# A change to a kernel

A Trainium2 kernel in raw Bass. Each change is traced through the code before it is run; then its result is given, and at the end why.

## The inputs

From the reference program:

~~~python
kernel_name = 'mk_seq_postln_d1_jaxref_r4_87d275'
~~~

The reference program's inputs, by name, type and shape:

~~~text
L0_attn_u: float32 [2, 2048, 512]
L0_attn_W_in: float32 [2184, 512]
L0_attn_conv_w: float32 [1152, 4]
L0_attn_conv_b: float32 [1152]
L0_attn_dt_bias: float32 [8]
L0_attn_A_log: float32 [8]
L0_attn_D: float32 [8]
L0_attn_norm_w: float32 [1024]
L0_attn_W_out: float32 [512, 1024]
L0_ffn_W_up: float32 [2048, 512]
L0_ffn_W_gate: float32 [2048, 512]
L0_ffn_W_down: float32 [512, 2048]
~~~

## The kernel

This version passes the check below. Parts that the changes do not touch are left out, as marked.

~~~python
from contextlib import ExitStack
import concourse.bass as bass
from concourse import mybir
F32 = mybir.dt.float32
F16 = mybir.dt.float16
ALU = mybir.AluOpType
ACT = mybir.ActivationFunctionType
AX = mybir.AxisListType
P = 128
D = 512
NB = 8
T = 512
C = T // P
H = 8
N = 64
KD = D // P
# ... lines 17 to 19 left out
COL_DT = COL_CB + 2 * N
WCOL = COL_DT + H
FW = KF * D
QW = FW // NB // 2
SU = 16.0
SW = 64.0
SY = 64.0
SX = 64.0
INV = 1.0 / (SU * SW)
XS = SY / (2.0 * SU * SW)
EPS = 1e-5
EPS_Q = 1e-8
ULP = 2.0 ** -23
BIG = 3
TILES = 2 * H + 1
SLOTS = 10
# ... lines 36 to 43 stand in the diff
    eng.wait_ge(sem, value)
def wait_apart(eng, sem, value, passed):
    wait(eng, sem, value)
    if not isinstance(value, int):
        eng.sem_inc(passed, 1)
def is_at(t, value):
    return isinstance(t, int) and t == value
def tile_bank(n, j):
    if is_at(n, 0):
        return j % BIG, j // BIG
# ... lines 54 to 59 stand in the diff
    return 2 * h + 1 if h < CB_AT else TILES - 1
def tile_column(j):
    return j * P if j < 2 * CB_AT else COL_CB if j == 2 * CB_AT else (j - 1) * P
def conv_weights(i):
    return i if i < CB_AT else H if i == CB_AT else CB_AT
def silu_count(n, i):
    return n * 10 + (i + 1 if i < CB_AT else i + 2)
def chunk_bank(n, c):
    g = 2 * TILES + c - (TILES if is_at(n, NB - 1) else 0)
    return g % BIG, n * 7 + g // BIG
def chunk_count(n, c):
    return n * 21 + (2 * TILES + c + 1 - (TILES if is_at(n, NB - 1) else 0))
def build(nc, a, out):
    with ExitStack() as ctx:
        keep = {
            "cum_dram": nc.dram_tensor("cum_dram", [2, C, H, P], F32, kind="Internal").ap(),
            "tern_dram": nc.dram_tensor("tern_dram", [3, NB, P, 2 * QW], F16, kind="Internal").ap(),
            "x1_dram": nc.dram_tensor("x1_dram", [NB, C, P, D], F32, kind="Internal").ap(),
            "weights": ctx.enter_context(nc.sbuf_tensor("weights", [P, 2 * KD * WCOL], F16)),
            "ident": ctx.enter_context(nc.sbuf_tensor("ident", [P, P], F32)),
            "ffn_scale": ctx.enter_context(nc.sbuf_tensor("ffn_scale", [P, 3], F32)),
            "exponent": ctx.enter_context(nc.sbuf_tensor("exponent", [P, C], F32)),
            "conv_buf": ctx.enter_context(nc.sbuf_tensor("conv_buf", [P, 2 * (4 + T) + 2 * T], F32)),
            "xin_in": ctx.enter_context(nc.semaphore("xin_in")),
            "tern_in": [ctx.enter_context(nc.semaphore(f"tern_in{w}")) for w in range(3)],
        }
        keep["passed"] = {e: ctx.enter_context(nc.semaphore(f"passed_{e}")) for e in ("sp", "pe", "pool", "dve")}
        stage_a(nc, a, keep)
        stage_b(nc, keep, out)
def stage_a(nc, a, keep):
    cum_dram, tern_dram, x1_dram = keep["cum_dram"], keep["tern_dram"], keep["x1_dram"]
    weights, ident, ffn_scale, exponent = keep["weights"], keep["ident"], keep["ffn_scale"], keep["exponent"]
    passed = keep["passed"]
    with ExitStack() as ctx:
        def sb(name, shape, dt=F32):
            return ctx.enter_context(nc.sbuf_tensor(name, shape, dt))
        def sem(name):
            return ctx.enter_context(nc.semaphore(name))
        def bank(name):
            return ctx.enter_context(nc.psum_tensor(name, [P, 512], F32))
        w_in = weights[:, :].rearrange("p (s k e) -> p s k e", s=2, k=KD)
        w_out = sb("w_out", [P, 2, H, D], F16)
# ... lines 102 to 109 left out
        a_log = sb("a_log", [P, H])
        a_pos = sb("a_pos", [P, H])
# ... lines 112 to 114 left out
        norm_s = sb("norm_s", [P, H])
        raw = sb("raw", [P, 2, 2048])
        y_hi, y_lo = (raw[:, k, :].bitcast(F16).rearrange("p (h t) -> p h t", h=H) for k in range(2))
        raw_q = sb("raw_q", [P, 2, QW])
        abs_sum = sb("abs_sum", [P, 3, 4])
# ... lines 120 to 125 left out
        u_raw = conv_buf[:, 0:KD * T]
        pre = conv_buf[:, 0:2 * (4 + T)].rearrange("p (b t) -> p b t", b=2)
        acc = conv_buf[:, 2 * (4 + T):].rearrange("p (b t) -> p b t", b=2)
        u_hi = sb("u_hi", [P, KD * T], F16)
        u_lo = sb("u_lo", [P, KD * T], F16)
# ... lines 131 to 139 left out
        cum_b = sb("cum_b", [P, H, C, P])
# ... lines 141 to 158 left out
        u_tok = sb("u_tok", [P, 2, D])
        res = sb("res", [P, 2, D])
# ... lines 161 to 163 left out
        rstd = sb("rstd", [P, 2])
        ms = sb("ms", [P, C])
        rms = sb("rms", [P, C])
        ring = [bank(f"ring{k}") for k in range(BIG)]
        p_turn, p_st, p_y, p_misc, p_ssq = (bank(x) for x in ("p_turn", "p_st", "p_y", "p_misc", "p_ssq"))
        consts_in = sem("consts_in")
        raw_in = [sem(f"raw_in{k}") for k in range(2)]
        rawq_in = [sem(f"rawq_in{k}") for k in range(2)]
        u_in = sem("u_in")
        utok_in = [sem(f"utok_in{k}") for k in range(2)]
        cumt_out = sem("cumt_out")
        cumb_in = [sem(f"cumb_in{h}") for h in range(H)]
        x1_out = [sem(f"x1_out{k}") for k in range(2)]
        tern_out = [sem(f"tern_out{k}") for k in range(2)]
        made = sem("made")
        consts_ok = sem("consts_ok")
# ... lines 180 to 186 stand in the diff
        tneg_ok = sem("tneg_ok")
        tern_ok = sem("tern_ok")
        u_hi_ok = sem("u_hi_ok")
        u_lo_ok = sem("u_lo_ok")
        big_full = sem("big_full")
        big_free = [sem(f"big_free{k}") for k in range(BIG)]
        halo_ok = sem("halo_ok")
        tap_ok = sem("tap_ok")
        th_ok = sem("th_ok")
        silu_ok = sem("silu_ok")
        thz_ok = sem("thz_ok")
        misc_full = sem("misc_full")
        misc_free = sem("misc_free")
        dt_v = sem("dt_v")
        dt_a = sem("dt_a")
        cum_ok = sem("cum_ok")
# ... lines 203 to 216 left out
        yg_ok = sem("yg_ok")
        yhi_ok = sem("yhi_ok")
        ylo_ok = sem("ylo_ok")
        sq_ok = sem("sq_ok")
        sqsum_ok = sem("sqsum_ok")
        ssq_full = sem("ssq_full")
        ms_ok = sem("ms_ok")
        rms_ok = sem("rms_ok")
        stat_ok = sem("stat_ok")
        mv_ok = sem("mv_ok")
        var_ok = sem("var_ok")
        rstd_ok = sem("rstd_ok")
        x1_ok = sem("x1_ok")
        def raw_piece(m):
            if m < N_IN:
                c0, w = PIECES[m]
# ... lines 233 to 241 stand in the diff
            return raw_in[m % 2], 16 * (m // 2 + 1)
        def run_steps(eng, step):
            step(0, 0)
            with eng.Fori(0, (NB - 2) // 2) as i:
                step(i * 2 + 1, 1)
                step(i * 2 + 2, 0)
            step(NB - 1, 1)
            step(NB, 0)
        block = ctx.enter_context(nc.Block())
        @block.sync
# ... lines 252 to 262 stand in the diff
                wait_apart(sp, misc_free, n * 3 + 2, passed["sp"])
                sp.dma_start(cum_dram[par].rearrange("c h p -> (c h) p"), cum_t[:, :]).then_inc(cumt_out, 16)
                sp.wait_ge(cumt_out, n * 16 + 16)
            def load_cum(n, par, h):
                wait_apart(sp, seg_ok, n * H + (h + 1 - H), passed["sp"])
                wait_apart(sp, grow_ok, n * H + (h + 1 - H), passed["sp"])
                src = cum_dram[par, :, h, :].rearrange("(o c) p -> o c p", o=1).broadcast_to([P, C, P])
                sp.dma_start(cum_b[:, h, :, :], src).then_inc(cumb_in[h], 16)
            def store_x1(n, c):
                wait_apart(sp, x1_ok, n * C + (c + 1), passed["sp"])
                sp.dma_start(x1_dram[n, c], res[:, c % 2, :]).then_inc(x1_out[c % 2], 16)
            def load_utok(n, c):
                wait_apart(sp, stat_ok, n * C + (c - 1), passed["sp"])
# ... lines 276 to 292 stand in the diff
                        wait_apart(sp, silu_ok, t * 10 + 10, passed["sp"])
                        sp.dma_start(u_raw, a["u_t"][t + 1]).then_inc(u_in, 16)
                    if s == 0 and not is_at(t, 0):
                        load_utok(t - 1, 2)
                        load_utok(t - 1, 3)
                        store_x1(t - 1, 0)
                        store_x1(t - 1, 1)
                    if s == 1 and not is_at(t, 0):
                        store_x1(t - 1, 2)
                        store_x1(t - 1, 3)
                    if is_at(t, NB):
                        continue
                    if s == 2:
                        load_utok(t, 0)
                        load_utok(t, 1)
                    if s <= 5:
                        wait_apart(sp, tern_ok, t * 6 + (s - 1), passed["sp"])
                        sp.dma_start(raw_q[:, s % 2, :],
                                     a["w_ffn"][s // 2, t, :, (s % 2) * QW:(s % 2 + 1) * QW]).then_inc(rawq_in[s % 2], 16)
                    if 3 <= s <= 8:
                        k = s - 3
                        wait_apart(sp, tern_ok, t * 6 + (k + 1), passed["sp"])
                        sp.dma_start(tern_dram[k // 2, t, :, (k % 2) * QW:(k % 2 + 1) * QW],
                                     tern[:, k % 2, :]).then_inc(tern_out[k % 2], 16)
                    if is_at(t, NB - 1):
                        if s == 9:
                            sp.wait_ge(silu_ok, NB * 10)
                            sp.dma_start(conv_buf[:, 0:C * D].rearrange("p (c d) -> p c d", c=C),
# ... lines 321 to 339 left out
        def _(pe):
            def dt_proj(n):
                pe.wait_ge(u_lo_ok, n + 1)
                if is_at(n, 0):
                    pe.wait_ge(w_lo_ok, 1)
                wait(pe, misc_free, n * 3)
                for c in range(C):
                    i = 0
                    for us, ws in ((u_hi, 0), (u_lo, 0), (u_hi, 1)):
                        for k in range(KD):
                            mm = pe.matmul(p_misc[:, c * H:(c + 1) * H], us[:, k * T + c * P:k * T + (c + 1) * P],
                                           w_in[:, ws, k, COL_DT:COL_DT + H], start=(i == 0), stop=(i == 3 * KD - 1))
# ... lines 352 to 360 left out
                pe.transpose(p_misc[0:C * H, 0:P], cum[:, par, :, :].rearrange("p c h -> p (c h)"),
                             ident[:, :]).then_inc(misc_full, 1)
            def tile(n, j):
                b, used = tile_bank(n, j)
                wait(pe, big_free[b], used)
                col = tile_column(j)
                if is_at(n, 0) and col % 512 == 0 and col < COL_CB:
                    pe.wait_ge(w_lo_ok, col // 512 + 2)
                i = 0
                for k in range(KD):
                    for us, ws in ((u_hi, 0), (u_lo, 0), (u_hi, 1)):
                        mm = pe.matmul(ring[b][:, :], w_in[:, ws, k, col:col + P], us[:, k * T:(k + 1) * T],
                                       start=(i == 0), stop=(i == 3 * KD - 1))
                        i += 1
                mm.then_inc(big_full, 1)
            def chunk_out(n, c):
# ... lines 377 to 387 stand in the diff
                        i += 1
                mm.then_inc(big_full, 1)
            def cb(t):
                pe.wait_ge(silu_ok, t * 10 + 10)
                pe.wait_ge(misc_free, t * 3 + 2)
                for c in range(C):
                    mm = pe.matmul(p_misc[:, c * P:(c + 1) * P], b_ch[:, c * P:(c + 1) * P],
                                   c_ch[:, c * P:(c + 1) * P], start=True, stop=True)
                mm.then_inc(misc_full, 1)
            def turn_b(t):
                wait_apart(pe, turn_free, t * 9, passed["pe"])
                for c in range(C):
                    mm = pe.transpose(p_turn[:, c * N:(c + 1) * N], b_ch[:, c * P:(c + 1) * P], ident[0:N, 0:N])
                mm.then_inc(turn_full, 1)
            def turn_x(t, h):
                pe.wait_ge(turn_free, t * 9 + (h + 1))
# ... lines 404 to 459 left out
                        tile(t + 1, tile_of_conv(s - 2 if s < 9 else QC - 1))
                        tile(t + 1, tile_of_z(s - 2))
                    if s == 8 and more:
                        tile(t + 1, tile_of_conv(CB_AT))
                    if s == 5 and more:
                        cum_proj(t + 1)
                    if s == 6 and more:
                        cum_turn(t + 1, 1 - par)
                    if s < H:
                        states(t, s)
                    if 1 <= s <= H:
                        outputs(t, s - 1)
                    if s < H - 1:
                        turn_x(t, s + 1)
            run_steps(pe, step)
        @block.scalar
# ... lines 476 to 498 stand in the diff
                    act.wait_ge(big_full, tile_count(n - 1, TILES - 1))
                act.activation(u_hi[:, :], u_raw, ACT.Copy, scale=SU).then_inc(u_hi_ok, 1)
            def conv_in(n, par, i):
                j = tile_of_conv(i)
                q = conv_weights(i)
                b, used = tile_bank(n, j)
                v = n * QC + i
                buf = (par + i) % 2
                act.wait_ge(big_full, tile_count(n, j))
                wait(act, tap_ok, v * 3 - 3)
                wait(act, silu_ok, silu_count(n, i - 2))
                act.activation(pre[:, buf, 3:3 + T], ring[b][:, :], ACT.Copy, scale=INV)
                act.activation(acc[:, buf, :], ring[b][:, :], ACT.Identity, bias=tap_bias[:, q:q + 1],
                               scale=tap3[:, q:q + 1]).then_inc(big_free[b], 1)
            def conv_tanh(n, par, i):
# ... lines 514 to 516 left out
                act.activation(th[:, buf, :], acc[:, buf, :], ACT.Tanh,
                               scale=1.0 if i == CB_AT else 1.0 / XS).then_inc(th_ok, 1)
            def z_tanh(n, h):
                b, _ = tile_bank(n, tile_of_z(h))
# ... lines 521 to 524 left out
                act.activation(thz[:, h % 2, :], ring[b][:, :], ACT.Tanh, scale=0.5 * INV).then_inc(thz_ok, 1)
            def dt_exp(n):
                act.wait_ge(dt_v, n * DT_V + 2)
                act.activation(dt_e[:, :, :], dt_n[:, :, :], ACT.Exp).then_inc(dt_a, 1)
# ... lines 529 to 531 left out
            def decay(n, par):
                act.wait_ge(misc_free, n * 3 + 1)
                act.activation(dec[:, par, :, :], darg[:, :, :], ACT.Exp).then_inc(dec_ok, 1)
            def exps(t, par, h):
# ... lines 536 to 538 left out
                wait(act, y_full, t * H + (h - 1))
                for c in range(C):
                    ins = act.activation(seg[:, h % 2, c, :], cum_b[:, h, c, :], ACT.Relu,
                                         bias=cum[:, par, c, h:h + 1], scale=-1.0)
                ins.then_inc(seg_ok, 1)
                act.activation(grow[:, h % 2, :, :], cum_b[0:N, h, :, :], ACT.Exp).then_inc(grow_ok, 1)
                act.wait_ge(seg_ok, t * H + (h + 1))
                act.activation(seg[:, h % 2, :, :], seg[:, h % 2, :, :], ACT.Exp, scale=-1.0).then_inc(e_ok, 1)
            def gated(t, h):
                act.wait_ge(yg_ok, t * H + (h + 1))
                if h == 0 and not is_at(t, 0):
                    act.wait_ge(big_full, chunk_count(t - 1, C - 1))
                act.activation(y_hi[:, h, :], yg[:, :], ACT.Copy).then_inc(yhi_ok, 1)
                if h == 0:
                    wait(act, ssq_full, t)
                    act.activation(sq_sum[:, :], yg[:, :], ACT.Square, scale=1.0 / SY).then_inc(sq_ok, 1)
# ... lines 555 to 565 stand in the diff
            act.wait_ge(consts_ok, 7)
            done = 0
            for h in range(H):
                if h == CB_AT:
                    conv_in(0, 0, CB_AT)
                    conv_tanh(0, 0, CB_AT)
                i = h if h < CB_AT else QC - 1
                conv_in(0, 0, i)
                z_tanh(0, h)
                conv_tanh(0, 0, i)
                if h == 0:
                    w_hi(3)
# ... lines 578 to 587 stand in the diff
            while done < N_ABS:
                abs_piece(done)
                done += 1
            def step(t, par):
                if is_at(t, NB):
                    return
                more = not is_at(t, NB - 1)
                for s in range(SLOTS):
                    if s == 3 and more:
                        dt_exp(t + 1)
                    if s == 4 and more:
                        dt_ln(t + 1)
                    if s == 6 and more:
                        decay(t + 1, 1 - par)
                    if s < H:
                        exps(t, par, s)
# ... lines 604 to 607 left out
                    if s == 0 and more:
                        split_u(t + 1)
                    if s == 9 and more:
                        conv_tanh(t + 1, 1 - par, CB_AT)
                        conv_in(t + 1, 1 - par, QC - 1)
                    if s >= 2 and more:
                        z_tanh(t + 1, s - 2)
                        conv_tanh(t + 1, 1 - par, s - 2 if s < 9 else QC - 1)
            run_steps(act, step)
        @block.gpsimd
        def _(pool):
            pool.memset(ident[:, :], 0.0).then_inc(made, 1)
            pool.memset(tri[:, :], 1.0).then_inc(made, 1)
            pool.wait_ge(made, 2)
            pool.affine_select(out=ident[:, :], in_=ident[:, :], compare_op=ALU.not_equal, fill=1.0, base=0,
                               pattern=[[-1, P]], channel_multiplier=1).then_inc(made, 1)
            pool.affine_select(out=tri[:, :], in_=tri[:, :], compare_op=ALU.is_ge, fill=0.0, base=0,
                               pattern=[[1, P]], channel_multiplier=-1).then_inc(made, 1)
            pool.memset(exponent[:, :], -0.5).then_inc(made, 1)
            pool.memset(c_dec[:, :, :, :], 0.0).then_inc(made, 1)
# ... lines 628 to 633 stand in the diff
            def norm_root(n, c):
                pool.wait_ge(var_ok, n * C + (c + 1))
                pool.tensor_tensor(rstd[:, c % 2:c % 2 + 1], var_e[:, c % 2:c % 2 + 1], exponent[:, 0:1],
                                   ALU.pow).then_inc(rstd_ok, 1)
            def b_decay(t, par, h):
                if h == 0:
                    pool.wait_ge(turn_free, t * 9 + 1)
                    pool.wait_ge(dec_ok, t + 1)
                wait(pool, st_full, t * H + (h - 1))
                pool.tensor_tensor(b_dec[:, h % 2, :, :], b_tok[:, :, :],
                                   dec[:, par, :, h:h + 1].broadcast_to([P, C, N]), ALU.mult).then_inc(bdec_ok, 1)
            def state0(t, par, h):
                wait_apart(pool, y_full, t * H + (h - 1), passed["pool"])
                pool.tensor_copy(st[0:N, h % 2, 0, :], carry[:, par, h, :]).then_inc(st0_ok, 1)
            def c_decay(t, h):
                pool.wait_ge(grow_ok, t * H + (h + 1))
                pool.tensor_tensor(c_dec[0:N, h % 2, :, :], grow[:, h % 2, :, :],
                                   c_ch[:, :].rearrange("n (c p) -> n c p", c=C), ALU.mult).then_inc(cdec_ok, 1)
            def gate(t, h):
                pool.wait_ge(y_ok, t * H + (h + 1))
                wait(pool, ylo_ok, t * H + h)
                wait(pool, sq_ok, t * H + h)
                pool.tensor_tensor(yg[:, :], y_ch[:, :], z_ch[:, h, :], ALU.mult).then_inc(yg_ok, 1)
            def y_low(t, h):
                wait_apart(pool, yhi_ok, t * H + (h + 1), passed["pool"])
                pool.tensor_tensor(y_lo[:, h, :], yg[:, :], y_hi[:, h, :], ALU.subtract).then_inc(ylo_ok, 1)
            def add_squares(t, h):
                pool.wait_ge(sq_ok, t * H + (h + 1))
                wait(pool, sqsum_ok, t * (H - 1) + (h - 1))
                pool.tensor_tensor(sq_sum[:, :], sq_sum[:, :], sq[:, :], ALU.add).then_inc(sqsum_ok, 1)
# ... lines 664 to 667 left out
                    if s < H and not is_at(t, NB):
                        b_decay(t, par, s)
                    if s >= 2 and not is_at(t, NB):
                        gate(t, s - 2)
                    if s < H and not is_at(t, NB):
                        state0(t, par, s)
                        c_decay(t, s)
                    if s >= 2 and not is_at(t, NB):
                        y_low(t, s - 2)
                    if s >= 3 and not is_at(t, NB):
                        add_squares(t, s - 2)
                    if s <= 1 and not is_at(t, 0):
                        norm_root(t - 1, 2 * s)
                        norm_root(t - 1, 2 * s + 1)
            run_steps(pool, step)
        @block.vector
# ... lines 684 to 700 stand in the diff
                                         ALU.subtract).then_inc(u_lo_ok, 1)
            def conv(n, par, i):
                b, used = tile_bank(n, tile_of_conv(i))
                q = conv_weights(i)
                v = n * QC + i
                buf = (par + i) % 2
                dve.wait_ge(big_free[b], used + 1)
                dve.tensor_copy(pre[:, buf, 0:3], halo[:, par, q, :]).then_inc(halo_ok, 1)
                dve.wait_ge(halo_ok, v + 1)
                dve.tensor_copy(halo[:, par, q, :], pre[:, buf, T:T + 3])
                for k in range(3):
                    tap = 2 - k
                    if k:
                        dve.wait_ge(tap_ok, v * 3 + k)
                    dve.scalar_tensor_tensor(acc[:, buf, :], pre[:, buf, tap:tap + T], taps[:, q, tap:tap + 1],
                                             acc[:, buf, :], ALU.mult, ALU.add).then_inc(tap_ok, 1)
            def silu(n, par, i):
# ... lines 718 to 721 left out
                if q < H:
                    dve.scalar_tensor_tensor(x_ch[:, q, :], th[:, buf, :], 1.0, acc[:, buf, :], ALU.add,
                                             ALU.mult).then_inc(silu_ok, 1)
                    return
                wait(dve, cdec_ok, n * H)
                dve.scalar_tensor_tensor(c_ch[:, :], th[0:N, buf, :], 1.0, acc[0:N, buf, :], ALU.add,
                                         ALU.mult).then_inc(silu_ok, 1)
                dve.scalar_tensor_tensor(b_ch[:, :], th[N:P, buf, :], 1.0, acc[N:P, buf, :], ALU.add,
                                         ALU.mult).then_inc(silu_ok, 1)
            def z_gate(n, h):
# ... lines 732 to 734 left out
                dve.scalar_tensor_tensor(z_ch[:, h, :], thz[:, h % 2, :], 1.0, ring[b][:, :], ALU.add,
                                         ALU.mult).then_inc(big_free[b], 1)
            def dt_first(n):
                base = n * DT_V
                dve.wait_ge(misc_full, n * 4 + 1)
                dve.scalar_tensor_tensor(dt_x[:, :, :], p_misc[:, 0:C * H].rearrange("p (c h) -> p c h", c=C), INV,
                                         dt_bias[:, :].unsqueeze(1).broadcast_to([P, C, H]), ALU.mult,
                                         ALU.add).then_inc(dt_v, 1)
                dve.wait_ge(dt_v, base + 1)
                dve.scalar_tensor_tensor(dt_n[:, :, :], dt_x[:, :, :], -1.0, dt_x[:, :, :], ALU.mult,
                                         ALU.min).then_inc(dt_v, 1)
            def dt_second(n):
                base = n * DT_V
                dve.wait_ge(dt_a, n * 2 + 1)
                dve.tensor_scalar(dt_w[:, :, :], dt_e[:, :, :], 1.0, 1.0 + ULP, ALU.add, ALU.max).then_inc(dt_v, 1)
                dve.wait_ge(dt_v, base + 3)
                dve.tensor_scalar(dt_m[:, :, :], dt_w[:, :, :], -1.0, None, ALU.add).then_inc(dt_v, 1)
                dve.wait_ge(dt_v, base + 4)
                dve.reciprocal(dt_r[:, :, :], dt_m[:, :, :]).then_inc(dt_v, 1)
            def dt_third(n, par):
# ... lines 755 to 757 left out
                dve.tensor_tensor(dt_q[:, :, :], dt_l[:, :, :], dt_r[:, :, :], ALU.mult).then_inc(dt_v, 1)
                dve.wait_ge(dt_v, base + 6)
                dve.tensor_tensor(dt_s[:, :, :], dt_q[:, :, :], dt_e[:, :, :], ALU.mult).then_inc(dt_v, 1)
                dve.wait_ge(dt_v, base + 7)
                dve.scalar_tensor_tensor(dts[:, par, :, :], dt_x[:, :, :], 0.0, dt_s[:, :, :], ALU.max,
                                         ALU.add).then_inc(dt_v, 1)
                dve.wait_ge(dt_v, base + 8)
                dve.tensor_tensor(da[:, :, :], dts[:, par, :, :], a_neg[:, :].unsqueeze(1).broadcast_to([P, C, H]),
                                  ALU.mult).then_inc(dt_v, 1)
            def cum_read(n, par):
# ... lines 768 to 771 left out
                dve.tensor_tensor(darg[:, :, :], p_misc[:, C * H:2 * C * H].rearrange("p (c h) -> p c h", c=C),
                                  cum[:, par, :, :], ALU.subtract).then_inc(misc_free, 1)
# ... lines 774 to 777 left out
            def cb_read(t):
                dve.wait_ge(misc_full, t * 4 + 4)
                dve.tensor_tensor(cb_mask[:, :, :], p_misc[:, :].rearrange("p (c s) -> p c s", c=C),
                                  tri[:, :].unsqueeze(1).broadcast_to([P, C, P]), ALU.mult).then_inc(misc_free, 1)
# ... lines 782 to 785 left out
            def x_dt(t, par, h):
                dve.wait_ge(turn_full, t * 9 + (h + 2))
                wait(dve, y_full, t * H + (h - 1))
                dve.tensor_tensor(xdt[:, h % 2, :, :], p_turn[:, :].rearrange("p (c e) -> p c e", c=C),
                                  dts[:, par, :, h:h + 1].broadcast_to([P, C, P]), ALU.mult).then_inc(turn_free, 1)
            def within(t, h):
# ... lines 792 to 794 left out
                dve.tensor_tensor(seg[:, h % 2, :, :], seg[:, h % 2, :, :], cb_mask[:, :, :], ALU.mult).then_inc(m_ok, 1)
            def state_update(t, par, h, c):
# ... lines 797 to 803 left out
                dve.scalar_tensor_tensor(dst, st[0:N, h % 2, c, :], grow[:, h % 2, c, P - 1:P],
                                         p_st[0:N, c * P:(c + 1) * P], ALU.mult, ALU.add).then_inc(st_ok, 1)
            def skip(t, h):
                dve.wait_ge(y_full, t * H + (h + 1))
                wait(dve, yg_ok, t * H + h)
                dve.scalar_tensor_tensor(y_ch[:, :], x_ch[:, h, :], d_skip[:, h:h + 1], p_y[:, :],
                                         ALU.mult, ALU.add).then_inc(y_ok, 1)
            def mean_square(n):
                k = (SY * SW) ** 2
                dve.wait_ge(ssq_full, n + 1)
                dve.tensor_scalar(ms[:, :], p_ssq[:, 0:C], k / (H * P), k * EPS, ALU.mult, ALU.add).then_inc(ms_ok, 1)
            def residual(n, c):
# ... lines 816 to 821 left out
                dve.scalar_tensor_tensor(res[:, c % 2, :], ring[b][:, :], rms[:, c:c + 1], u_tok[:, c % 2, :],
                                         ALU.mult, ALU.add).then_inc(big_free[b], 1)
                dve.wait_ge(big_free[b], used + 1)
                dve.bn_stats(stats[:, c % 2, :], res[:, c % 2, :]).then_inc(stat_ok, 1)
                wait_apart(dve, stat_ok, n * C + (c + 1), passed["dve"])
                dve.bn_aggr(mv[:, c % 2, :], stats[:, c % 2, :]).then_inc(mv_ok, 1)
                dve.wait_ge(mv_ok, n * C + (c + 1))
                dve.tensor_scalar(var_e[:, c % 2:c % 2 + 1], mv[:, c % 2, 1:2], EPS, None, ALU.add).then_inc(var_ok, 1)
            def normalise(n, c):
                dve.wait_ge(rstd_ok, n * C + (c + 1))
                dve.tensor_scalar(res[:, c % 2, :], res[:, c % 2, :], mv[:, c % 2, 0:1], rstd[:, c % 2:c % 2 + 1],
                                  ALU.subtract, ALU.mult).then_inc(x1_ok, 1)
            def quantise(t, k):
                w, half = k // 2, k % 2
                dve.wait_ge(rawq_in[half], t * 48 + 16 * (k // 2 + 1))
                dve.tensor_scalar(tneg[:, half, :], raw_q[:, half, :], nthr[:, w:w + 1], -1.0, ALU.is_ge,
                                  ALU.add).then_inc(tneg_ok, 1)
                dve.wait_ge(tneg_ok, t * 6 + (k + 1))
                wait(dve, tern_out[half], t * 48 + 16 * (k // 2))
                dve.scalar_tensor_tensor(tern[:, half, :], raw_q[:, half, :], thr[:, w:w + 1], tneg[:, half, :],
# ... lines 842 to 847 stand in the diff
                dve.tensor_scalar(tap_bias[:, q], conv_b[:, q], k, None, ALU.mult).then_inc(consts_ok, 1)
                dve.tensor_scalar(tap3[:, q], conv_w[:, q, 3], k * INV, None, ALU.mult).then_inc(consts_ok, 1)
            dve.tensor_scalar(norm_s[:, :], norm_w[:, :], SW, None, ALU.mult).then_inc(consts_ok, 1)
# ... lines 851 to 863 stand in the diff
                    silu(0, 0, CB_AT)
                i = h if h < CB_AT else QC - 1
                conv(0, 0, i)
                if h == 0:
                    cum_read(0, 0)
                    cum_turned(0)
                z_gate(0, h)
# ... lines 871 to 880 stand in the diff
            dve.wait_ge(scale_ok, 1)
            dve.tensor_scalar(thr[:, :], ffn_scale[:, :], 0.5, None, ALU.mult).then_inc(scale_ok, 1)
            dve.tensor_scalar(nthr[:, :], ffn_scale[:, :], -0.5, None, ALU.mult).then_inc(scale_ok, 1)
            dve.wait_ge(scale_ok, 3)
            def step(t, par):
                if is_at(t, NB):
                    mean_square(t - 1)
                    for c in range(C):
                        residual(t - 1, c)
                        if c:
                            normalise(t - 1, c - 1)
                    normalise(t - 1, C - 1)
                    return
                more = not is_at(t, NB - 1)
                for s in range(SLOTS):
                    before = s <= 1 and not is_at(t, 0)
# ... lines 897 to 923 left out
                    elif s >= 2 and more:
# ... lines 925 to 932 left out
                    if s == 0 and more:
                        split_u(t + 1)
# ... lines 935 to 949 left out
def stage_b(nc, keep, out):
    tern_dram, x1_dram = keep["tern_dram"], keep["x1_dram"]
    weights, ident, ffn_scale, exponent = keep["weights"], keep["ident"], keep["ffn_scale"], keep["exponent"]
    passed = keep["passed"]
    with ExitStack() as ctx:
        def sb(name, shape, dt=F32):
            return ctx.enter_context(nc.sbuf_tensor(name, shape, dt))
        def sem(name):
            return ctx.enter_context(nc.semaphore(name))
        def bank(name):
            return ctx.enter_context(nc.psum_tensor(name, [P, 512], F32))
        t_ug_k = weights[:, 0:2 * FW].rearrange("p (w k e) -> p w k e", w=2, k=KD)
        t_down = sb("t_down", [P, KF, D], F16)
# ... lines 963 to 965 left out
        x_in = keep["conv_buf"][:, 0:C * D].rearrange("p (c d) -> p c d", c=C)
        x_hi = sb("x_hi", [P, 2, KD, T], F16)
        x_lo = sb("x_lo", [P, 2, KD, T], F16)
        x_res = sb("x_res", [P, 2, D])
# ... lines 970 to 974 left out
        res = sb("ffn_res", [P, 2, D])
# ... lines 976 to 979 left out
        y = sb("ffn_y", [P, 2, D])
# ... lines 981 to 1016 left out
        def _(sp):
            def load_x(n):
                wait_apart(sp, px_full, n * KD, passed["sp"])
                sp.dma_start(x_in[:, :, :], x1_dram[n].rearrange("c p d -> p c d")).then_inc(xin_in, 16)
            def load_res(n, c):
                wait_apart(sp, res_ok, n * C + (c - 1), passed["sp"])
                sp.dma_start(x_res[:, c % 2, :], x1_dram[n, c]).then_inc(xres_in[c % 2], 16)
            def store(n, c):
                wait_apart(sp, y_ok, n * C + (c + 1), passed["sp"])
# ... lines 1026 to 1044 left out
        def _(pe):
            def turn(n, k):
                if k == 0:
                    pe.wait_ge(xin_in, n * 16 + 16)
                wait(pe, xlo_ok, n * KD + (k - 1))
# ... lines 1050 to 1052 left out
            def up_gate(n, par, m):
                if m == 0:
                    pe.wait_ge(xlo_ok, n * KD + KD)
                for w, banks, read, full in ((0, p_up, act_ok, up_full), (1, p_gate, hid_ok, gate_full)):
# ... lines 1057 to 1060 left out
                    for k in range(KD):
                        for xs in (x_hi, x_lo):
                            mm = pe.matmul(banks[m % 2][:, :], t_ug_k[:, w, k, m * P:(m + 1) * P], xs[:, par, k, :],
                                           start=(i == 0), stop=(i == 2 * KD - 1))
# ... lines 1065 to 1079 left out
            for k in range(KD):
                turn(0, k)
            for m in range(KF):
                up_gate(0, 0, m)
                if m >= KF - KD:
                    turn(1, m - (KF - KD))
# ... lines 1086 to 1095 left out
        def _(act):
            def x_high(n, par, k):
                act.wait_ge(px_full, n * KD + (k + 1))
                if k == 0:
                    wait(act, gate_full, n * KF - KF)
                act.activation(x_hi[:, par, k, :], p_x[k % 2][:, :], ACT.Copy, scale=SX).then_inc(xhi_ok, 1)
            def hidden(n, par, m):
                act.wait_ge(up_full, n * KF + (m + 1))
                wait(act, act_ok, n * KF + (m - 1))
                act.activation(th[:, m % 2, :], p_up[m % 2][:, :], ACT.Tanh, scale=tanh_scale[:, 0:1]).then_inc(th_ok, 1)
# ... lines 1106 to 1108 left out
                act.activation(h_hi[:, par, m, :], hid[:, m % 2, :], ACT.Copy).then_inc(hhi_ok, 1)
            for k in range(KD):
                x_high(0, 0, k)
            act.wait_ge(scales_ok, 3)
            for m in range(KF):
                hidden(0, 0, m)
                if m >= KF - KD:
                    x_high(1, 1, m - (KF - KD))
# ... lines 1117 to 1124 left out
        def _(pool):
# ... lines 1126 to 1132 left out
        def _(dve):
            def x_low(n, par, k):
                dve.wait_ge(xhi_ok, n * KD + (k + 1))
                dve.scalar_tensor_tensor(x_lo[:, par, k, :], p_x[k % 2][:, :], SX, x_hi[:, par, k, :], ALU.mult,
                                         ALU.subtract).then_inc(xlo_ok, 1)
            def hidden(n, m):
                dve.wait_ge(th_ok, n * KF + (m + 1))
                dve.scalar_tensor_tensor(act_up[:, m % 2, :], th[:, m % 2, :], 1.0, p_up[m % 2][:, :], ALU.add,
                                         ALU.mult).then_inc(act_ok, 1)
# ... lines 1142 to 1144 left out
                dve.scalar_tensor_tensor(hid[:, m % 2, :], act_up[:, m % 2, :], hid_scale[:, 0:1], p_gate[m % 2][:, :],
                                         ALU.mult, ALU.mult).then_inc(hid_ok, 1)
            def hidden_low(n, par, m):
                dve.wait_ge(hhi_ok, n * KF + (m + 1))
                dve.tensor_tensor(h_lo[:, par, m, :], hid[:, m % 2, :], h_hi[:, par, m, :], ALU.subtract).then_inc(hlo_ok, 1)
            def residual(n, c):
                dve.wait_ge(down_full, n * C + (c + 1))
                dve.wait_ge(xres_in[c % 2], n * 32 + 16 * (c // 2 + 1))
                dve.scalar_tensor_tensor(res[:, c % 2, :], p_down[c % 2][:, :], out_scale[:, 0:1], x_res[:, c % 2, :],
                                         ALU.mult, ALU.add).then_inc(res_ok, 1)
                dve.wait_ge(res_ok, n * C + (c + 1))
                dve.bn_stats(stats[:, c % 2, :], res[:, c % 2, :]).then_inc(stat_ok, 1)
                wait_apart(dve, stat_ok, n * C + (c + 1), passed["dve"])
                dve.bn_aggr(mv[:, c % 2, :], stats[:, c % 2, :]).then_inc(mv_ok, 1)
                dve.wait_ge(mv_ok, n * C + (c + 1))
                dve.tensor_scalar(var_e[:, c % 2:c % 2 + 1], mv[:, c % 2, 1:2], EPS, None, ALU.add).then_inc(var_ok, 1)
            def normalise(n, c):
                dve.wait_ge(rstd_ok, n * C + (c + 1))
                wait(dve, y_out[c % 2], n * 32 + 16 * (c // 2))
                dve.tensor_scalar(y[:, c % 2, :], res[:, c % 2, :], mv[:, c % 2, 0:1], rstd[:, c % 2:c % 2 + 1],
                                  ALU.subtract, ALU.mult).then_inc(y_ok, 1)
            dve.tensor_scalar(tanh_scale[:, :], ffn_scale[:, 0:1], 0.5 / SX, None, ALU.mult).then_inc(scales_ok, 1)
            dve.tensor_scalar(hid_scale[:, :], ffn_scale[:, 0:1], 0.5 / SX / SX, None, ALU.mult).then_inc(scales_ok, 1)
            dve.tensor_tensor(out_scale[:, :], ffn_scale[:, 1:2], ffn_scale[:, 2:3], ALU.mult).then_inc(scales_ok, 1)
            dve.wait_ge(scales_ok, 3)
            for k in range(KD):
                x_low(0, 0, k)
            for m in range(KF):
# ... lines 1173 to 1175 left out
                if m >= KF - KD:
                    x_low(1, 1, m - (KF - KD))
# ... lines 1178 to 1194 left out
def kernel(L0_attn_u, L0_attn_W_in, L0_attn_conv_w, L0_attn_conv_b, L0_attn_dt_bias, L0_attn_A_log, L0_attn_D,
# ... lines 1196 to 1201 left out
    u_blk = u.reshape(nseq, NB // nseq, C, P, D).transpose(1, 0, 2, 3, 4).reshape(NB, C, P, D)
# ... lines 1203 to 1205 left out
    xz = np.stack([x.reshape(H, P, D), z.reshape(H, P, D)], axis=1).reshape(2 * inner, D)
    w_in = np.concatenate([xz, c, b, dt], axis=0)
# ... lines 1208 to 1214 left out
    arrays = {
        "u_t": u_blk.reshape(NB, T, KD, P).transpose(0, 3, 2, 1).reshape(NB, P, KD * T),
        "u_tok": u_blk,
        "w_in": w_in.T.reshape(KD, P, WCOL).transpose(1, 0, 2),
        "w_out": tiles(np.asarray(L0_attn_W_out).T),
# ... lines 1220 to 1224 left out
        "a_log": np.asarray(L0_attn_A_log),
# ... lines 1226 to 1230 left out
    out = nc.dram_tensor("out", (NB, C, P, D), F32, kind="ExternalOutput").ap()
# ... lines 1232 to 1234 left out
    return np.ascontiguousarray(got.reshape(NB // nseq, nseq, T, D).transpose(1, 0, 2, 3).reshape(nseq, NB // nseq * T, D))
~~~

## The check

Each version is built for the chip and then run in the instruction-level simulator with its race detector on. The run must end, and the outputs must be finite and agree with the reference within bounds. A version can fail by a data race, a semaphore race, a deadlock, NaN or inf, wrong values, a read of memory that it has not written, or a refusal by the build. The simulator fills memory that was never written with NaN and refuses most reads of bytes that still belong to an earlier tile.

## Change 1, to the kernel above

~~~diff
--- before.py
+++ after.py
@@ -36,8 +36,7 @@
 CB_AT = 7
 DT_V = 9
 PIECES = [(COL_CB, 2 * N + H)] + [(c0, 512) for c0 in range(0, COL_CB, 512)]
-N_IN, N_OUT, N_ABS = len(PIECES), 2, 12
-N_RAW = N_IN + N_OUT + N_ABS
+N_IN, N_ABS = len(PIECES), 12
 def wait(eng, sem, value):
     if isinstance(value, int) and value <= 0:
         return
@@ -54,6 +53,8 @@
     return (j - C) % BIG, n * 7 + (j - C) // BIG
 def tile_count(n, j):
     return j + 1 if is_at(n, 0) else n * 21 + (j - C + 1)
+def abs_engine(i):
+    return (1, i // 3 + 1) if i % 3 == 2 else (0, i - i // 3 + 1)
 def tile_of_conv(i):
     return 2 * i if i <= CB_AT else 2 * CB_AT + 1
 def tile_of_z(h):
@@ -180,7 +181,9 @@
         a_exp = sem("a_exp")
         w_hi_ok = sem("w_hi_ok")
         w_lo_ok = sem("w_lo_ok")
-        abs_ok = sem("abs_ok")
+        wout_in = sem("wout_in")
+        wout_ok = sem("wout_ok")
+        abs_ok = [sem(f"abs_ok{k}") for k in range(2)]
         abs_col_ok = sem("abs_col_ok")
         abs_full = sem("abs_full")
         scale_ok = sem("scale_ok")
@@ -233,9 +236,6 @@
                 dst = raw[:, m % 2, 0:KD * w].rearrange("p (k e) -> p k e", k=KD)
                 return a["w_in"][:, :, c0:c0 + w], dst
             i = m - N_IN
-            if i < N_OUT:
-                return a["w_out"][:, 2048 * i:2048 * (i + 1)], raw[:, m % 2, :]
-            i -= N_OUT
             src = a["w_ffn"][i // 4, 2 * (i % 4):2 * (i % 4) + 2].rearrange("n p q -> p n q")
             return src, raw[:, m % 2, :].rearrange("p (n q) -> p n q", n=2)
         def raw_arrived(m):
@@ -252,11 +252,12 @@
         def _(sp):
             def load_raw(m):
                 i = m - 2
-                if 0 <= i < N_IN + N_OUT:
+                if 0 <= i < N_IN:
                     wait_apart(sp, w_hi_ok, i + 1, passed["sp"])
                     wait_apart(sp, w_lo_ok, i + 1, passed["sp"])
                 elif i >= 0:
-                    wait_apart(sp, abs_ok, i - N_IN - N_OUT + 1, passed["sp"])
+                    k, count = abs_engine(i - N_IN)
+                    sp.wait_ge(abs_ok[k], count)
                 src, dst = raw_piece(m)
                 sp.dma_start(dst, src).then_inc(raw_in[m % 2], 16)
             def store_cum(n, par):
@@ -276,17 +277,20 @@
                 sp.dma_start(u_tok[:, c % 2, :], a["u_tok"][n, c]).then_inc(utok_in[c % 2], 16)
             load_raw(0)
             sp.dma_start(u_raw, a["u_t"][0]).then_inc(u_in, 16)
+            load_raw(1)
             for dst, src in ((conv_w[:, :, :], a["conv_w"]), (conv_b[:, :], a["conv_b"]), (norm_w[:, :], a["norm_w"])):
                 sp.dma_start(dst, src).then_inc(consts_in, 16)
             for dst, src in ((dt_bias, a["dt_bias"]), (a_log, a["a_log"]), (d_skip, a["d_skip"])):
                 sp.dma_start(dst[:, :], src.rearrange("(o h) -> o h", o=1).broadcast_to([P, H])).then_inc(consts_in, 16)
-            for m in range(1, N_IN):
+            for m in range(2, N_IN):
                 load_raw(m)
+            sp.dma_start(cum_b[:, :, :, :].rearrange("p h c t -> p (h c t)"), a["w_out"]).then_inc(wout_in, 16)
+            for i in range(N_ABS):
+                load_raw(N_IN + i)
             store_cum(0, 0)
+            sp.wait_ge(wout_ok, 3)
             for h in range(H):
                 load_cum(0, 0, h)
-            for m in range(N_IN, N_RAW):
-                load_raw(m)
             def step(t, par):
                 for s in range(SLOTS):
                     if s == 0 and not (is_at(t, NB) or is_at(t, NB - 1)):
@@ -377,11 +381,12 @@
                 b, used = chunk_bank(n, c)
                 pe.wait_ge(big_free[b], used)
                 if c == 0:
-                    pe.wait_ge(ylo_ok, n * H + H)
                     if is_at(n, 0):
-                        pe.wait_ge(w_lo_ok, N_IN + N_OUT)
+                        pe.wait_ge(wout_ok, 3)
                 i = 0
                 for h in range(H):
+                    if c == 0 and (h == 0 or h >= H - 2):
+                        pe.wait_ge(ylo_ok, n * H + max(h + 1, H - 2))
                     for ys, ws in ((y_hi, 0), (y_hi, 1), (y_lo, 0)):
                         mm = pe.matmul(ring[b][:, :], ys[:, h, c * P:(c + 1) * P], w_out[:, ws, h, :],
                                        start=(i == 0), stop=(i == 3 * H - 1))
@@ -476,23 +481,16 @@
         def _(act):
             def w_hi(m):
                 act.wait_ge(*raw_arrived(m))
-                if m < N_IN:
-                    c0, w = PIECES[m]
-                    act.activation(w_in[:, 0, :, c0:c0 + w], raw[:, m % 2, 0:KD * w].rearrange("p (k e) -> p k e", k=KD),
-                                   ACT.Copy, scale=SW).then_inc(w_hi_ok, 1)
+                c0, w = PIECES[m]
+                act.activation(w_in[:, 0, :, c0:c0 + w], raw[:, m % 2, 0:KD * w].rearrange("p (k e) -> p k e", k=KD),
+                               ACT.Copy, scale=SW).then_inc(w_hi_ok, 1)
+            def abs_piece(i):
+                if abs_engine(i)[0] != 0:
                     return
-                if m == N_IN:
-                    act.wait_ge(consts_ok, 7)
-                for k in range(4):
-                    h = 4 * (m - N_IN) + k
-                    ins = act.activation(w_out[:, 0, h, :], raw[:, m % 2, k * D:(k + 1) * D], ACT.Copy,
-                                         scale=norm_s[:, h:h + 1])
-                ins.then_inc(w_hi_ok, 1)
-            def abs_piece(i):
-                m = N_IN + N_OUT + i
+                m = N_IN + i
                 act.wait_ge(*raw_arrived(m))
                 act.activation(raw[:, m % 2, :], raw[:, m % 2, :], ACT.Abs,
-                               accum_out=abs_sum[:, i // 4, i % 4:i % 4 + 1]).then_inc(abs_ok, 1)
+                               accum_out=abs_sum[:, i // 4, i % 4:i % 4 + 1]).then_inc(abs_ok[0], 1)
             def split_u(n):
                 act.wait_ge(u_in, n * 16 + 16)
                 if not is_at(n, 0):
@@ -555,11 +553,11 @@
                 else:
                     wait(act, sqsum_ok, t * (H - 1) + (h - 1))
                     act.activation(sq[:, :], yg[:, :], ACT.Square, scale=1.0 / SY).then_inc(sq_ok, 1)
-            act.wait_ge(consts_in, 16 * 6)
-            act.activation(a_pos[:, :], a_log[:, :], ACT.Exp).then_inc(a_exp, 1)
             w_hi(0)
             split_u(0)
             w_hi(1)
+            act.wait_ge(consts_in, 16 * 6)
+            act.activation(a_pos[:, :], a_log[:, :], ACT.Exp).then_inc(a_exp, 1)
             dt_exp(0)
             dt_ln(0)
             w_hi(2)
@@ -578,10 +576,7 @@
                     decay(0, 0)
                 elif h == 1:
                     w_hi(4)
-                elif h == 2:
-                    w_hi(N_IN)
-                    w_hi(N_IN + 1)
-                else:
+                elif h >= 3:
                     for _ in range(2):
                         abs_piece(done)
                         done += 1
@@ -628,6 +623,17 @@
             pool.memset(st[:, :, :, :], 0.0).then_inc(made, 1)
             pool.memset(carry[:, :, :, :], 0.0).then_inc(made, 1)
             pool.wait_ge(made, 8)
+            pool.wait_ge(consts_ok, 7)
+            pool.wait_ge(wout_in, 16)
+            for h in range(H):
+                ins = pool.tensor_scalar(cum_b[:, h, :, :], cum_b[:, h, :, :], norm_s[:, h:h + 1], None, ALU.mult)
+            ins.then_inc(wout_ok, 1)
+            pool.wait_ge(wout_ok, 1)
+            rows = cum_b[:, :, :, :].rearrange("p h c t -> p (h c t)")
+            w_out_hi, w_out_lo = (w_out[:, k, :, :].rearrange("p h d -> p (h d)") for k in range(2))
+            pool.tensor_copy(w_out_hi, rows).then_inc(wout_ok, 1)
+            pool.wait_ge(wout_ok, 2)
+            pool.tensor_tensor(w_out_lo, rows, w_out_hi, ALU.subtract).then_inc(wout_ok, 1)
             def rms_root(n):
                 pool.wait_ge(ms_ok, n + 1)
                 pool.tensor_tensor(rms[:, :], ms[:, :], exponent[:, :], ALU.pow).then_inc(rms_ok, 1)
@@ -684,17 +690,17 @@
         def _(dve):
             def w_lo(m):
                 dve.wait_ge(w_hi_ok, m + 1)
-                if m < N_IN:
-                    c0, w = PIECES[m]
-                    dve.scalar_tensor_tensor(w_in[:, 1, :, c0:c0 + w],
-                                             raw[:, m % 2, 0:KD * w].rearrange("p (k e) -> p k e", k=KD), SW,
-                                             w_in[:, 0, :, c0:c0 + w], ALU.mult, ALU.subtract).then_inc(w_lo_ok, 1)
+                c0, w = PIECES[m]
+                dve.scalar_tensor_tensor(w_in[:, 1, :, c0:c0 + w],
+                                         raw[:, m % 2, 0:KD * w].rearrange("p (k e) -> p k e", k=KD), SW,
+                                         w_in[:, 0, :, c0:c0 + w], ALU.mult, ALU.subtract).then_inc(w_lo_ok, 1)
+            def abs_piece(i):
+                if abs_engine(i)[0] != 1:
                     return
-                for k in range(4):
-                    h = 4 * (m - N_IN) + k
-                    ins = dve.scalar_tensor_tensor(w_out[:, 1, h, :], raw[:, m % 2, k * D:(k + 1) * D],
-                                                   norm_s[:, h:h + 1], w_out[:, 0, h, :], ALU.mult, ALU.subtract)
-                ins.then_inc(w_lo_ok, 1)
+                m = N_IN + i
+                dve.wait_ge(*raw_arrived(m))
+                dve.tensor_reduce(abs_sum[:, i // 4, i % 4:i % 4 + 1], raw[:, m % 2, :], AX.X, ALU.add,
+                                  apply_absolute_value=True).then_inc(abs_ok[1], 1)
             def split_u(n):
                 dve.wait_ge(u_hi_ok, n + 1)
                 dve.scalar_tensor_tensor(u_lo[:, :], u_raw, SU, u_hi[:, :], ALU.mult,
@@ -842,6 +848,9 @@
                                          ALU.is_gt, ALU.add).then_inc(tern_ok, 1)
             dve.memset(ones[:, :], 1.0)
             dve.memset(halo[:, :, :, :], 0.0)
+            w_lo(0)
+            split_u(0)
+            w_lo(1)
             dve.wait_ge(consts_in, 16 * 6)
             for q, k in ((slice(0, H), 0.5 * XS), (slice(H, QC), 0.5)):
                 dve.tensor_scalar(taps[:, q, :], conv_w[:, q, :], k, None, ALU.mult).then_inc(consts_ok, 1)
@@ -851,13 +860,11 @@
             dve.wait_ge(a_exp, 1)
             dve.tensor_scalar(a_neg[:, :], a_pos[:, :], -1.0, None, ALU.mult).then_inc(consts_ok, 1)
             dve.wait_ge(consts_ok, 8)
-            w_lo(0)
-            split_u(0)
-            w_lo(1)
             dt_first(0)
             dt_second(0)
             dt_third(0, 0)
             w_lo(2)
+            done = 0
             for h in range(H):
                 if h == CB_AT:
                     conv(0, 0, CB_AT)
@@ -871,10 +878,15 @@
                 silu(0, 0, i)
                 if h < 2:
                     w_lo(3 + h)
-                if h == 2:
-                    w_lo(N_IN)
-                    w_lo(N_IN + 1)
-            dve.wait_ge(abs_ok, N_ABS)
+                if h >= 3:
+                    for _ in range(2):
+                        abs_piece(done)
+                        done += 1
+            while done < N_ABS:
+                abs_piece(done)
+                done += 1
+            for k, count in (abs_engine(N_ABS - 2), abs_engine(N_ABS - 1)):
+                dve.wait_ge(abs_ok[k], count)
             dve.tensor_reduce(abs_col[:, :], abs_sum[:, :, :], AX.X, ALU.add).then_inc(abs_col_ok, 1)
             dve.wait_ge(abs_full, 1)
             dve.tensor_scalar(ffn_scale[:, :], p_ssq[:, 0:3], 1.0 / (FW * P), EPS_Q, ALU.mult, ALU.add).then_inc(scale_ok, 1)
~~~

### Trace

1. Hunks in order.
   - The constants drop N_OUT and N_RAW. `abs_engine` is new.
   - Semaphores: `abs_ok` becomes a list of two, and `wout_in` and `wout_ok` are added.
   - `raw_piece` loses its w_out branch, and `load_raw` gets new waits.
   - The SP preamble is reordered and w_out is loaded into `cum_b`.
   - `chunk_out` splits its `ylo_ok` wait and swaps `w_lo_ok` for `wout_ok`.
   - ACT drops w_out, takes two thirds of the abs pieces, and computes `a_exp` later.
   - Pool scales and splits w_out from `cum_b`.
   - DVE drops w_out, takes one third of the abs pieces, and runs `w_lo`/`split_u` before the constants.

2. Does `abs_engine` count correctly? Pieces 0,1,3,4,6,7,9,10 give (0,1)…(0,8), since `i - i//3 + 1` yields 1,2,3,4,5,6,7,8. Pieces 2,5,8,11 give (1,1),(1,2),(1,3),(1,4). Each engine takes its pieces in increasing order and increments once per piece, so count and position agree. Each element of `abs_ok` has one incrementing engine.

3. `load_raw` slots. PIECES has five entries, so N_IN=5.
   - m=5 and m=6 have i=3 and i=4 and wait for `w_hi_ok`/`w_lo_ok` at 4 and 5.
   - m=7 has i=5 and waits for abs piece 0, which read m=5, the same slot 1.
   - m=9 waits `abs_engine(2)` = (1,1), the DVE read of m=7.
   - m=16 waits `abs_engine(9)` = (0,7), the ACT use of m=14.

   Every overwrite follows the consumer of that slot. `raw_in[m % 2]` has only one load outstanding per slot, so no later DMA can fill an earlier count.

4. Can the two engines and SP block each other? In the h loop both engines advance `done` by two from h=3: pieces 0,1 at h=3; 2,3 at h=4; 4,5 at h=5; 6,7 at h=6; 8,9 at h=7; then 10,11.
   - DVE piece 2 at h=4 needs the load freed by ACT piece 0 at h=3.
   - ACT piece 4 at h=5 needs DVE piece 2 at h=4. ACT's `conv_tanh` at h=5 needs DVE's conv at h=5, which follows piece 2.
   - DVE piece 5 needs ACT piece 3 at h=4. ACT piece 7 at h=6 needs DVE piece 5 at h=5.
   - ACT piece 10 needs DVE piece 8, and DVE piece 11 needs ACT piece 9.

   Each dependency points at an earlier place in the other program, so there is no cycle.

5. SP now runs `store_cum(0, 0)` after all abs loads. Does anything before those loads need `cum_b`? ACT reads it in `exps`, called from `step`, after the whole preamble. DVE's printed preamble calls (`cum_read`, `cum_turned`, conv, silu, z_gate) feed `misc_free`, which SP only waits on. SP reaches the store once ACT has done piece 9, and nothing printed in that path waits on the stored result.

6. The early reorder: DVE runs `w_lo(0)`, `split_u(0)`, `w_lo(1)`, which need `w_hi_ok` 1, `u_hi_ok` 1 and `w_hi_ok` 2. ACT supplies these from `raw_in` and `u_in` without DVE. Then ACT waits `consts_in` 96 and does `a_exp`, and DVE's constants follow. `load_raw(1)` has i=-1 and no wait. `load_raw(2)` waits `w_lo_ok` 1, which no longer depends on the constants, and the six constant loads are issued before it. `dt_first` still follows `consts_ok` 8. ACT still has `act.wait_ge(consts_ok, 7)` before `conv_in`, so the removed wait inside `w_hi` costs nothing.

7. Pool w_out. The DMA writes `cum_b` as [P, 4096] fp32: H·C·P = 8·4·128 = 4096, matching the two 2048-column slices used before. Head h is 512 contiguous columns, equal to D, so `cum_b[:, h]` pairs with `norm_s[:, h:h+1]`. `consts_ok` reaches 6 from the two loop trips and 7 with `norm_s`, so Pool's wait at 7 covers it. All operands are SBUF, as Pool requires.

8. Only the last of eight Pool multiplies increments. Is the first covered? The Trainium skill's GPSIMD page says each Q7 core owns 16 partitions, starts the next instruction after finishing its own share, and signals completion once writes have landed on all cores. Completion of the eighth therefore implies the first seven, and none crosses partitions. Copy and subtract are then separated by waits at 1 and 2. The result is hi = f16(w·norm_s) and lo = the fp32 remainder, the same split as before.

9. Is `cum_b` reused too soon? `load_cum(0, 0, h)` comes after `sp.wait_ge(wout_ok, 3)`, when the subtract has finished reading `rows`. `wout_ok` is incremented by Pool alone. Its DMA is issued after `load_raw(4)`, which needs `w_lo_ok` 3, reached without Pool beyond the `made` memsets and selects, which precede the new Pool waits.

10. `chunk_out`: at h=0 the wait is n·8+6, at h=6 it is 7, at h=7 it is 8. Heads 0 to 5 are covered by 6. `y_low` waits `yhi_ok` for the same head, so `y_hi` is covered too. The chunks with c above 0 follow on the same queue. The call sites are left out, so n may be a loop expression for block 0 and `is_at(n, 0)` may not fire. The w_out order still holds, since Pool's `ylo_ok` increments come after its w_out instructions. Waiting inside an open group is harmless: PE issues its matmuls in order and the bank was claimed through `big_free`.

11. `y_hi` and `y_lo` alias `raw`. The last users are m=16 in slot 0 (DVE, piece 11) and m=15 in slot 1 (ACT, piece 10). ACT writes `y_hi` after `yg_ok`, which descends from DVE's `skip` after piece 11. Pool writes `y_lo` after `yhi_ok`, which ACT raises after piece 10. DVE piece 8 in slot 1 precedes `skip` too. No overlap remains.

12. `abs_sum`: ACT and DVE write distinct columns `[i // 4, i % 4]`. The final reduce waits (0,8) and (1,4), so a same-engine stale read, of which the VectorE page warns, is closed. The reduce takes [P, 2048] fp32 into [P, 1] along X, legal on the free axis. `apply_absolute_value=True` is a builder argument on which the Trainium skill does not say. No tile grows and three semaphores are added.

13. Weighing: no ordering gap or miscount was found. The riskiest new access is w_out staged in `cum_b`, closed by `sp.wait_ge(wout_ok, 3)`; next is the raw slot shared by two engines, closed by `sp.wait_ge(abs_ok[k], count)`. The residual doubt is builder acceptance of the new operands. The forecast is that the check passes.

Verdict before the run: it passes the check (chance of passing: 84 in 100).

### Result

The version passed the check.

## Why change 1 passed

A near version failed with a data race:

~~~text
RaceCondition: Single-core race (core 0)
READ(raw) without proper synchronization with prior op WRITE(raw) which is Activation instruction #833, but this READ is only synchronized with Activation instructions through #832.
Prior Instruction I-4538 : ACT Activation wait:S[yg_ok]>=62 out=[dt.float16@raw_set+2560:[[8192, 128], [1, 512]]] in=[dt.float32@yg_set:[[512, 128], [1, 512]], 0, 1, 0] func=ActivationFunctionType.Copy  update:S[yhi_ok]++1
[cut]
~~~

From that version to this one:

~~~diff
--- before.py
+++ after.py
@@ -386,6 +386,6 @@
                 i = 0
                 for h in range(H):
-                    if c == 0 and h >= H - 2:
-                        pe.wait_ge(ylo_ok, n * H + (h + 1))
+                    if c == 0 and (h == 0 or h >= H - 2):
+                        pe.wait_ge(ylo_ok, n * H + max(h + 1, H - 2))
                     for ys, ws in ((y_hi, 0), (y_hi, 1), (y_lo, 0)):
                         mm = pe.matmul(ring[b][:, :], ys[:, h, c * P:(c + 1) * P], w_out[:, ws, h, :],
~~~

The easiest place to break is `chunk_out`, where one wait on all eight heads became staged waits. `y_hi` and `y_lo` are views of `raw`. ACT writes `y_hi[:, h, :]`, then Pool writes `y_lo[:, h, :]` after `yhi_ok`. In this code, `ylo_ok` at n·8+h+1 therefore covers both writes for heads 0 to h.

With H = 8, `n * H + max(h + 1, H - 2)` gives n·8+6 at h = 0, then n·8+7 at h = 6 and n·8+8 at h = 7. Heads 0 to 5 are covered before the first matmul, and each of the last two before its own. Chunks with c above 0 follow on the same PE queue.

The near version waited only under `h >= H - 2`, so no `ylo_ok` wait in `chunk_out` preceded heads 0 to 5. Its message names I-4538, waiting `yg_ok` >= 62 = 7·8+6: block 7, head 5. The output offset 2560 is 5·512 F16 elements, again head 5. The unnamed READ(raw) is likely the PE matmul of that head, ordered only through Activation #832, not #833. The added h = 0 wait reaches 62 there, which Pool posts only after that write.

The deciding rule, that a read must be ordered after the write, comes from the message. The chip was not run.

The trace in hindsight. The forecast was right. Step 10 decided it: the waits 6, 7 and 8 above n·8 cover heads 0 to 5, then 6, then 7. That is exactly the place where the near version raced, though step 13 ranked the staging of w_out in `cum_b` as riskiest.

Step 8 is false in "lo = the fp32 remainder": `w_out` is `[P, 2, H, D], F16`, so the remainder is stored rounded to F16. Step 5 is false where it says that conv, silu and z_gate feed `misc_free`: in the printed code `conv` increments `halo_ok` and `tap_ok`, `silu` increments `silu_ok`, and `z_gate` increments `big_free`; its conclusion does not rest on this.

Steps 5 and 10 rested partly on left-out lines, and step 10 said so for the call sites. The result settles the open doubt of steps 12 and 13: the build accepted `apply_absolute_value=True` and the outputs agreed with the reference.

To carry over. When one wait for all heads is split into later waits inside a matmul loop, list for each head the count that its first read needs, and check that a wait reaching it stands before that read, the early heads included.
